# A change to a kernel

A Trainium2 kernel in raw Bass. Each change is traced through the code before it is run; then its result is given, and at the end why.

## The inputs

From the reference program:

~~~python
kernel_name = 'mk_adaln_attn_ffn_d1_seqx_r8_363b51'
~~~

The reference program's inputs, by name, type and shape:

~~~text
x: float32 [128, 32, 256]
itok_B_1_198: int32 [128]
itok_B_0_6: int32 [128]
L0_cond_weights: float32 [200, 32, 32]
L0_attn_W_qkv: float32 [8192, 256]
L0_attn_W_z: float32 [4096, 256]
L0_attn_W_b: float32 [32, 256]
L0_attn_W_a: float32 [32, 256]
L0_attn_conv_w: float32 [8192, 1, 4]
L0_attn_dt_bias: float32 [32]
L0_attn_A_log: float32 [32]
L0_attn_norm_w: float32 [128]
L0_attn_W_out: float32 [256, 4096]
L0_cond2_W: float32 [256, 256]
L0_cond2_A: float32 [8, 16, 256]
L0_cond2_Bm: float32 [8, 256, 16]
L0_cond2_scalings: float32 [8]
L0_ffn_W1: float32 [1024, 256]
L0_ffn_W2: float32 [256, 1024]
L0_ffn_W3: float32 [1024, 256]
~~~

## The kernel

This version passes the check below. Parts that the changes do not touch are left out, as marked.

~~~python
from contextlib import ExitStack
import numpy as np
import concourse.bass as bass
from concourse import mybir
F32 = mybir.dt.float32
F32R = mybir.dt.float32r
I32 = mybir.dt.int32
U32 = mybir.dt.uint32
ALU = mybir.AluOpType
ACT = mybir.ActivationFunctionType
P = 128
B, T, HID = 128, 32, 256
NTOK = B * T
QB = P // T
NQUAD = NTOK // P
CH = 512
NCH = NTOK // CH
QC = CH // P
BC = CH // T
KH = HID // P
NKH, NVH, HD, TAPS = 16, 32, 128, 4
NV = NVH // NKH
# ... lines 23 to 28 left out
AHEAD = 4
EARLY = 2 * NCH + AHEAD
def build_program(nc, x, itok_set, itok_ad, cond_w, w_qk, w_vz, w_o, w_ab, gate_col, norm_w,
                  lora_w, lora_a, lora_b, scal_col, ad_col, w1, w3, w2, had, ident_in, out):
    with ExitStack() as ctx:
        def sb(name, shape, dt=F32):
            return ctx.enter_context(nc.sbuf_tensor(name, shape, dt))
        def sem(name):
# ... lines 37 to 40 left out
        gates_d = nc.dram_tensor("gates_d", [2 * NVH, NTOK], F32, kind="Internal").ap()
        cums_d = nc.dram_tensor("cums_d", [NVH, NTOK], F32, kind="Internal").ap()
        xhi = sb("xhi", [P, KH, NTOK], F32R)
        xlo = sb("xlo", [P, KH, NTOK], F32R)
        acc = sb("acc", [P, NQUAD, HID])
        mixbuf = sb("mixbuf", [P, 8192], F32R)
        solve = sb("solve", [P, T * RW + 2 * NV * T * T])
        mixf = mixbuf[:, :].bitcast(F32)
        mixT = mixf.rearrange("p (v q t) -> p v q t", v=NV, q=NQUAD)
# ... lines 50 to 53 left out
        mix = solve[:, X0:X0 + NV * T * T].rearrange("p (v s t) -> p v s t", v=NV, s=T)
        step_tmp = sb("step_tmp", [P, NV * T * T // 4])
        beta_k_scale = step_tmp[:, 0:NV * T].rearrange("p (v t) -> p v t", v=NV)
        inv_norm = sb("inv_norm", [P, 2, T])
        gk = sb("gk", [P, 2, NV, T])
        beta_out_scale = gk[:, 1]
        ident = sb("ident", [P, P])
        ones = sb("ones", [P, 1])
        half = sb("half", [P, T // 2])
        wqk_in = sb("wqk_in", [P, 4 * P + 8])
# ... lines 64 to 69 stand in the diff
        taps_v = sb("taps_v", [P, NV, TAPS])
        wo_in = sb("wo_in", [P, NV * HID])
        wo_hi = sb("wo_hi", [P, NV, HID], F32R)
        wo_lo = sb("wo_lo", [P, NV, HID], F32R)
        nw = sb("nw", [P, 1])
        conv = sb("conv", [P, 2, CH])
        qkT = sb("qkT", [P, 2, 2, CH])
        y_halves = sb("y_halves", [P, 2, 2, CH], F32R)
        y_hi, y_lo = ([y_halves[:, h, p, :] for p in range(2)] for h in range(2))
        sqq = sb("sqq", [P, CH])
        rows = sb("rows", [P, 2, QC, RW])
        up_0 = qkT[:, 0, 0, :]
        vtok = sb("vtok", [P, CH])
        gateT = sb("gateT", [P, CH])
        conv_half = sb("conv_half", [P, CH])
        ysq = sb("ysq", [P, CH])
        ms = sb("ms", [P, 2, QC])
        rstd = sb("rstd", [P, 2, QC])
        small = sb("small", [P, 8])
        gate_cols = sb("gate_cols", [P, 2])
        idx = sb("idx", [P, 2], I32)
# ... lines 91 to 94 left out
        psRv = psR[:, 0:QC * RW].rearrange("p (q c) -> p q c", c=RW)
        ps_sums = psR[:, QC * RW:QC * RW + QC]
# ... lines 97 to 101 left out
        ld_idx, ld_gath, st_gath, ld_cw, ld_const = map(sem, (
            "ld_idx", "ld_gath", "st_gath", "ld_cw", "ld_const"))
        ld_xs = [sem(f"ld_x_chunk{g}") for g in range(NCH)]
        st_prods = [sem("st_prods_even"), sem("st_prods_odd")]
        zero_cw, cond_mm, cond_hi, cond_lo, gate_mm, gate_ev, wab_split = map(sem, (
            "zero_cw", "cond_mm", "cond_hi", "cond_lo", "gate_mm", "gate_ev", "wab_split"))
        betas_act, st_betas, dve_steps = map(sem, ("betas_act", "st_betas", "dve_steps"))
        g_act, g_abs, g_soft, g_cums, st_cums, consts_set, zero_mix, mask_set = map(sem, (
            "g_act", "g_abs", "g_soft", "g_cums", "st_cums", "consts_set", "zero_mix", "mask_set"))
        ld_wqk, ld_wvz, ld_wo, wqk_high, wvz_high, wqk_ready, wvz_ready = map(sem, (
            "ld_wqk", "ld_wvz", "ld_wo", "wqk_high", "wvz_high", "wqk_ready", "wvz_ready"))
        q_mm, k_mm, q_tap, k_tap, q_conv, k_conv, q_ready, k_ready, qk_chain = map(sem, (
            "q_mm", "k_mm", "q_tap", "k_tap", "q_conv", "k_conv", "q_ready", "k_ready", "qk_chain"))
        q_sq, prod_mm, rows_ev, ld_prods = map(sem, ("q_sq", "prod_mm", "rows_ev", "ld_prods"))
        ld_cums, ld_betas, diff_ready, diff_chain, dec_ready, solve_chain, mix_ready, st_mix, ld_mix = map(sem, (
            "ld_cums", "ld_betas", "diff_ready", "diff_chain", "dec_ready", "solve_chain", "mix_ready", "st_mix", "ld_mix"))
        v_mm, z_mm, v_tap, v_chain, v_conv, v_tr, v_tok, z_ready = map(sem, (
            "v_mm", "z_mm", "v_tap", "v_chain", "v_conv", "v_tr", "v_tok", "z_ready"))
# ... lines 120 to 126 stand in the diff
        x1_copy, x1_tr, x1_high, x1_low, xa_mm, xa_f, xa_high, xa_low, h_mm, h_high, h_low = map(sem, (
            "x1_copy", "x1_tr", "x1_high", "x1_low", "xa_mm", "xa_f", "xa_high", "xa_low", "h_mm", "h_high", "h_low"))
        up_mm, lin_mm, up_act, hid_f, hid_high, hid_low, ff_mm, ff_add, st_out = map(sem, (
            "up_mm", "lin_mm", "up_act", "hid_f", "hid_high", "hid_low", "ff_mm", "ff_add", "st_out"))
        cw_blk = solve[:, 0:NQUAD * P].rearrange("p (q d) -> p q d", d=P)
        gath = solve[:, 4096:4096 + T * T]
        cw = solve[:, 5120:5120 + NQUAD * T].rearrange("p (q d) -> p q d", d=T)
        GG = NCH // 2
        graw = solve[:, E0:E0 + GG * CH]
        gtmp = solve[:, X0:X0 + GG * CH]
        first_of = mixf[:, 0:GG * CH]
        AB = 2 * NVH
        wab_in = wvz_in[:, 0:KH * 3 * AB].rearrange("p (k n) -> p k n", k=KH)
# ... lines 140 to 145 stand in the diff
        w2_in = solve[:, 4096:6144].rearrange("p (j o) -> p j o", j=FT)
        lw_in = wqk_in[:, 0:KH * HID].rearrange("p (k o) -> p k o", k=KH)
        la_in = step_tmp[:, 0:HID].rearrange("p (k o) -> p k o", k=KH)
        lb_in = step_tmp[:, HID:2 * HID]
        hads = wo_in[:, 0:P]
        halves = [xh[:, :, :].rearrange("p k n -> p (k n)") for xh in (xhi, xlo)]
        w1h, w2h, w3h, lah, lbh, x1h, xah = ([h[:, a:b] for h in halves] for a, b in (
            (0, 2048), (2048, 4096), (4096, 6144), (6144, 6400), (6400, 6656), (6656, 7680), (7680, 8192)))
        lwh = [w[:, :, :].rearrange("p a b -> p (a b)") for w in (wqk_hi, wqk_lo)]
# ... lines 155 to 160 left out
        x1c = wvz_in[:, 0:QC * HID].rearrange("p (q h) -> p q h", q=QC)
# ... lines 162 to 169 left out
        waits_stood = sem("waits_stood")
        STEPS = T - 1
        EXP_SLOT = 1
        N_POW = 4
        BEFORE_CAUSE = -1000.0
        FIRST_SPLIT = 18
        BEFORE_STEPS = 1 + N_POW + 2 + 2 + 2 + 2 + 2
        N_PARTS = BEFORE_STEPS + 2 * STEPS + 1
        split_below = {0: FIRST_SPLIT}
        def periods():
            for i in range(NKH):
                n_qk = NCH if i < NKH - 3 else NCH - AHEAD if i == NKH - 3 else 0
# ... lines 182 to 192 left out
        def leave(eng, v0, heads, r):
# ... lines 194 to 197 left out
            rows_ = mix[:, vs, 0:r, r:T]
            return (lambda: eng.tensor_tensor(tmp, dec[:, vs, 0:r, r].unsqueeze(3).broadcast_to([P, heads, r, n]),
                                              mix[:, vs, r, r:T].unsqueeze(2).broadcast_to([P, heads, r, n]), ALU.mult),
                    lambda: eng.tensor_tensor(rows_, rows_, tmp, ALU.subtract))
        TH = T // 2
        prods_kq = prods[:, :, 0:2 * T].rearrange("p s (a t) -> p s a t", a=2)
        def region(h):
            return slice(h * TH, (h + 1) * TH), slice(h * TH, T), T - h * TH
        def start_at_one(eng, *sems):
            for s in sems:
                eng.sem_inc(s, 1)
        def alone(eng):
            eng.sem_inc(waits_stood, 1)
        block = ctx.enter_context(nc.Block())
        @block.sync
        def _(sp):
            xq = x.rearrange("(g q b) c h -> g (b c) q h", q=QC, b=QB)
            def load_x(g):
# ... lines 216 to 228 stand in the diff
            sp.dma_start(wvz_in[:, 0:KH * 3 * AB], w_ab).then_inc(ld_const, 16)
            sp.wait_ge(wqk_ready, 2)
            sp.dma_start(wqk_in[:, :], w_qk[1]).then_inc(ld_wqk, 16)
            sp.wait_ge(wab_split, 1)
            sp.dma_start(wvz_in[:, :], w_vz[0]).then_inc(ld_wvz, 16)
            sp.dma_start(wo_in[:, :], w_o[0]).then_inc(ld_wo, 16)
            beta_v = gates_d[NVH:2 * NVH].rearrange("(k v) (b t) -> k b v t", v=NV, t=T)
            cums_v = cums_d.rearrange("(k v) (b t) -> k b v t", v=NV, t=T)
            def by_head(rows):
                return rows.rearrange("h (n m c) -> m h n c", m=2, c=CH)
            def store_gates(dst, src, row0, done):
                for m in range(2):
                    r0 = m * AB + row0
                    sp.dma_start(by_head(dst)[m], src[r0:r0 + NVH, :].rearrange("h (n c) -> h n c", c=CH)).then_inc(done, 16)
# ... lines 243 to 246 left out
            def products(w0):
                for p in range(2):
                    sp.wait_ge(st_prods[p], (w0 + NCH) * 8 + 16)
            def load_prods(kk):
                sp.dma_start(solve[:, 0:T * RW],
                             prods_d[kk].rearrange("b t w -> b (t w)")).then_inc(ld_prods, 16)
            def store_mix(kk):
                sp.wait_ge(mix_ready, kk + 1)
                sp.dma_start(mix_d[kk].rearrange("b v s t -> b (v s t)"),
# ... lines 256 to 277 stand in the diff
                sp.wait_ge(wo_ready, NV * kk)
                sp.dma_start(wvz_in[:, :], w_vz[kk]).then_inc(ld_wvz, 16)
# ... lines 280 to 289 stand in the diff
            load_betas(0)
            load_qk(2)
            sp.wait_ge(diff_ready, 1)
            load_decays(1)
            load_qk(3)
            store_mix(0)
            sp.wait_ge(zero_mix, 1)
            load_mix_parts(0)
            products(NCH)
# ... lines 299 to 313 left out
            sp.wait_ge(wqk_ready, 2 * NKH)
            sp.wait_ge(wvz_ready, 4 * NKH)
            sp.wait_ge(wo_ready, NV * NKH)
            for dst, src in ((w1_in, w1), (w3_in, w3), (w2_in, w2), (lw_in, lora_w), (la_in, lora_a),
                             (lb_in, lora_b), (hads, had), (adi, itok_ad.partition_broadcast(P)),
                             (small[:, 2:3], scal_col), (small[:, 3:4], ad_col)):
                sp.dma_start(dst, src).then_inc(ld_ffn, 16)
            outq = out.rearrange("(c q b) t h -> c (b t) q h", q=QC, b=QB)
# ... lines 322 to 326 left out
        def _(pool):
# ... lines 328 to 331 left out
            pool.memset(ones[:, :], 1.0)
            pool.memset(half[:, :], -0.5)
            pool.memset(rows[:, :, :, :], 0.0).then_inc(consts_set, 1)
            pool.memset(mixf[:, GG * CH:], 0.0)
            pool.memset(first_of, 1.0).then_inc(mask_set, 1)
            pool.wait_ge(mask_set, 1)
            pool.memset(first_of.rearrange("p (b t) -> p b t", t=T)[:, :, 0:1], 0.0).then_inc(mask_set, 1)
# ... lines 339 to 343 left out
            def qk_rest(n):
                pool.wait_ge(wqk_high, 2 * n + 2)
                pool.tensor_tensor(wqk_lo[:, :, :], wqk_in[:, 0:4 * P].rearrange("p (a b) -> p a b", a=4),
                                   wqk_hi[:, :, :].bitcast(F32), ALU.subtract).then_inc(wqk_ready, 2)
# ... lines 348 to 351 left out
            def qk_rest_half(n, a):
                ks = slice(KH * a, KH * a + KH)
                pool.wait_ge(wqk_high, 2 * n + (a + 1))
                pool.tensor_tensor(wqk_lo[:, ks, :], wqk_in[:, KH * P * a:KH * P * (a + 1)].rearrange("p (a b) -> p a b", a=KH),
                                   wqk_hi[:, ks, :].bitcast(F32), ALU.subtract).then_inc(wqk_ready, 1)
# ... lines 357 to 363 left out
            split(wab_hi, wab_lo, wab_in, wab_split, 1)
            qk_rest(1)
            def solve_parts(kk, base):
# ... lines 367 to 385 left out
                def scale_q(h):
# ... lines 387 to 389 left out
                    link(pool.tensor_tensor(p, p, inv_norm[:, 1, c].unsqueeze(1).broadcast_to([P, TH, w]), ALU.mult))
# ... lines 391 to 397 left out
                def decay_q(h):
# ... lines 399 to 403 left out
                    link(pool.tensor_tensor(mix[:, :, r, c], dec[:, :, r, c],
                                            prods_kq[:, r, 1, c].unsqueeze(1).broadcast_to([P, NV, TH, w]), ALU.mult))
                def decay_k(h):
                    after()
                    r, c, w = region(h)
                    link(pool.tensor_tensor(dec[:, :, r, c], dec[:, :, r, c],
                                            prods_kq[:, r, 0, c].unsqueeze(1).broadcast_to([P, NV, TH, w]), ALU.mult))
                def beta_k(h):
                    after()
                    r, c, w = region(h)
                    link(pool.tensor_tensor(dec[:, :, r, c], dec[:, :, r, c],
                                            beta_k_scale[:, :, c].unsqueeze(2).broadcast_to([P, NV, TH, w]), ALU.mult))
# ... lines 416 to 421 left out
                def beta_out(h):
# ... lines 423 to 426 left out
                    ins = pool.tensor_tensor(mix[:, :, r, c], mix[:, :, r, c],
                                             beta_out_scale[:, :, r].unsqueeze(3).broadcast_to([P, NV, TH, w]), ALU.mult)
# ... lines 429 to 444 left out
            def subtract_decays(kk):
# ... lines 446 to 449 left out
                for h in range(2):
                    r, c, w = region(h)
                    last = pool.tensor_tensor(dec[:, :, r, c], g[:, :, c].unsqueeze(2).broadcast_to([P, NV, TH, w]),
                                              g[:, :, r].unsqueeze(3).broadcast_to([P, NV, TH, w]), ALU.subtract)
                last.then_inc(diff_chain, 1)
            def mask_decays(kk):
                pool.wait_ge(diff_chain, kk + 1)
                alone(pool)
                for h in range(2):
                    for v in range(NV):
                        b = dec[:, v, h * TH:(h + 1) * TH, h * TH:(h + 1) * TH]
                        last = pool.affine_select(out=b, in_=b, compare_op=ALU.is_ge, fill=BEFORE_CAUSE, base=0,
                                                  pattern=[[-1, TH], [1, TH]], channel_multiplier=0)
                last.then_inc(diff_ready, 1)
            def differences(kk):
                subtract_decays(kk)
                mask_decays(kk)
            def rstd_of(u, par):
                pool.wait_ge(ms_ready, u + 1)
                pool.tensor_tensor(rstd[:, par, :], ms[:, par, :], half[:, 0:QC], ALU.pow).then_inc(rstd_ready, 1)
            first_parts = solve_parts(0, 1)
# ... lines 471 to 483 stand in the diff
            def period(i, n_qk, n_before):
                first, last = isinstance(i, int) and i == 0, isinstance(i, int) and i == NKH - 1
                parts, splits_ = [], []
                if not last:
                    parts = solve_parts(i + 1, i * N_PARTS + (1 + N_PARTS))
                    if not (isinstance(i, int) and i == NKH - 2):
                        parts += [(lambda: subtract_decays(i + 2), 3000), (lambda: mask_decays(i + 2), 1900)]
                else:
                    splits_ = list(splits)
# ... lines 493 to 540 left out
            def x1_chunk(c):
                pool.tensor_copy(x1c, acc[:, bass.ds(c * QC, QC), :]).then_inc(x1_copy, 1)
# ... lines 543 to 555 left out
        def _(pe):
# ... lines 557 to 565 left out
            for g in range(NCH):
# ... lines 567 to 570 left out
                for k in range(KH):
                    for q in range(QC):
                        mm = pe.matmul(cond_banks[g % 3][k][:, q * P:(q + 1) * P], acc[:, g * QC + q, k * P:(k + 1) * P],
                                       cw_blk[:, g * QC + q, :], start=True, stop=True)
                mm.then_inc(cond_mm, 1)
            def gates_of(g):
                n, m = g // 2, g % 2
                ps = gate_banks[n % 2]
                if m == 0 and n >= 2:
                    pe.wait_ge(gate_ev, n - 1)
                win = slice(AB - AB * m, 3 * AB - AB * m)
                i = 0
                for k in range(KH):
                    for w, x_ in ((wab_hi, xhi), (wab_lo, xhi), (wab_hi, xlo)):
                        mm = pe.matmul(ps, w[:, k, win], x_[:, k, g * CH:(g + 1) * CH],
                                       start=(m == 0 and i == 0), stop=(m == 1 and i == 3 * KH - 1))
                        i += 1
                if m == 1:
                    mm.then_inc(gate_mm, 1)
            def qk_proj(w, par, c, first):
                for a, bank_, conv_done, mm_done in ((0, qk_banks[par][0], q_conv, q_mm),
                                                     (1, qk_banks[par][1], k_conv, k_mm)):
                    if not first:
                        pe.wait_ge(conv_done, w - 1)
                    three(bank_[:, :], wqk_hi, wqk_lo, KH * a, bass.ds(c, CH)).then_inc(mm_done, 1)
            def prods_of(w, par):
# ... lines 597 to 599 left out
                for q in range(QC):
                    for b in range(QB):
# ... lines 602 to 605 left out
                for q in range(QC):
                    for b in range(QB):
                        t0 = q * P + b * T
                        mm = pe.matmul(psRv[b * T:(b + 1) * T, q, 2 * T:2 * T + 1], sqq[:, t0:t0 + T], ones[:, 0:1],
                                       start=True, stop=True)
                mm.then_inc(prod_mm, 1)
            def stage1(w0, n_ch, first):
                for w in range(w0, w0 + 2):
                    if first:
                        pe.wait_ge(cond_hi, NCH - 1 + w)
# ... lines 616 to 623 stand in the diff
                        gates_of(g)
                    prods_of(w, w % 2)
            def v_proj(u, v, c):
                pe.wait_ge(v_conv, u + 1)
                three(psA[:, :], wvz_hi, wvz_lo, 4 * v, bass.ds(c, CH)).then_inc(v_mm, 1)
            def z_proj(u, v, c):
                pe.wait_ge(z_ready, u + 1)
                three(psB[:, :], wvz_hi, wvz_lo, 4 * v + 2, bass.ds(c, CH)).then_inc(z_mm, 1)
            def qk_half(w, a, c):
# ... lines 633 to 636 left out
                three(psQ[:, :], wqk_hi, wqk_lo, KH * a, bass.ds(c, CH)).then_inc((q_mm, k_mm)[a], 1)
            def turn_v(u, v):
                pe.wait_ge(v_conv, u + 1 + 1)
                pe.wait_ge(v_tok, u + 1)
                for q in range(QC):
                    mm = pe.transpose(psT[:, q * P:(q + 1) * P], conv[:, v, q * P:(q + 1) * P], ident[:, :])
                mm.then_inc(v_tr, 1)
            def sums_of(u):
                pe.wait_ge(y_sq, u + 1)
                pe.wait_ge(ms_ready, u)
                for q in range(QC):
                    for b in range(QB):
                        t0 = q * P + b * T
                        mm = pe.matmul(ps_sums[b * T:(b + 1) * T, q:q + 1], ysq[:, t0:t0 + T], ones[:, 0:1],
                                       start=True, stop=True)
                mm.then_inc(sum_mm, 1)
            def apply_mix(u, v, c):
                pe.wait_ge(v_tok, u + 1 + 1)
                pe.wait_ge(y_low, u + 1)
                for q in range(QC):
                    m0 = v * (NQUAD * P) + c + q * P
# ... lines 658 to 660 left out
            def out_proj(u, v, par):
                pe.wait_ge(acc_done, u + 1)
                pe.wait_ge(y_low, u + 2)
                for q in range(QC):
# ... lines 665 to 668 left out
            def period(i, n_qk, n_before):
                first, last = isinstance(i, int) and i == 0, isinstance(i, int) and i == NKH - 1
                def slot(j):
                    s, c, v = i * NU + j, j // 2, j % 2
                    if j < NU - 1:
                        if j == 0:
                            pe.wait_ge(wvz_ready, i * 4 + 3)
                        v_proj(s + 1, 1 - v, (j + 1) // 2 * CH)
# ... lines 677 to 679 left out
                    if c < n_qk:
                        if c == NCH - AHEAD:
                            pe.wait_ge(wqk_ready, i * 2 + (7 + v))
                        qk_half(i * NCH + (EARLY + c), v, (c + AHEAD) % NCH * CH)
                    turn_v(s, v)
                    if j < NV:
                        pe.wait_ge(wvz_ready, i * 4 + (2, 4)[j])
                    z_proj(s, v, c * CH)
                    done = half_of(i, j, n_qk, n_before)
                    if done and done[1] == 1:
                        pe.wait_ge(ms_ready, s - 1 if not first or j else 0)
                        prods_of(done[0], 0)
                    before = half_of(i, j - 1, n_qk, n_before) if j else None
                    if before and before[1] == 1:
                        pe.wait_ge(rows_ev, before[0] + 2)
# ... lines 695 to 701 stand in the diff
                    if not (first and j == 0):
                        if j in (1, 2):
                            pe.wait_ge(wo_ready, i * NV + j)
                        out_proj(s - 1, 1 - v, 1 - v)
# ... lines 706 to 725 stand in the diff
            pe.wait_ge(ld_ffn, 16 * 10)
            for j in range(FT):
                if j >= 2:
                    pe.wait_ge(had_ev, j - 1)
                pe.matmul((psA, psB)[j % 2][:, 0:HID], hads, w2_in[:, j, :], start=True, stop=True).then_inc(had_mm, 1)
            def three_of(ps, w, m, first=True, last=True):
                n, end = 0, 3 * len(w) - 1
                for a, b in zip(w, m):
                    for x_, y_ in ((0, 0), (1, 0), (0, 1)):
# ... lines 735 to 737 left out
            def turn_x1(c, first):
                pe.wait_ge(x1_copy, c + 1)
                for k, ps in ((0, psT), (1, psO)):
                    if not first:
                        pe.wait_ge(xa_f, c) if k == 0 else pe.wait_ge(x1_low, c * KH)
                    for q in range(QC):
# ... lines 744 to 771 left out
            def down(c, quads):
# ... lines 773 to 779 left out
                if quads[-1] == QC - 1:
# ... lines 781 to 792 left out
            down(NCH - 1, (0, 1))
            down(NCH - 1, (2, 3))
        @block.scalar
        def _(act):
            start_at_one(act, z_ready, v_tok, rows_ev)
            for s in st_prods:
                act.sem_inc(s, 16)
            def qk_high(n):
                act.wait_ge(ld_wqk, (n + 1) * 16)
# ... lines 802 to 807 stand in the diff
                    taps_set, 1)
            def qk_high_half(n, a):
                act.wait_ge(ld_wqk, (n + 1) * 16)
                act.wait_ge((q_mm, k_mm)[a], n * NCH)
# ... lines 812 to 817 stand in the diff
                last = act.activation(cw_blk[32 * b:32 * b + 32, :, 32 * b:32 * b + 32], cw[32 * b:32 * b + 32, :, :], ACT.Copy)
            last.then_inc(zero_cw, 1)
            for g in range(NCH):
                act.wait_ge(cond_mm, g + 1)
                for k in range(KH):
                    last = act.activation(xhi[:, k, g * CH:(g + 1) * CH], cond_banks[g % 3][k], ACT.Copy)
                last.then_inc(cond_hi, 1)
                if g == 1:
                    qk_high(0)
            def gate_out(n):
                if n == 0:
                    act.wait_ge(ld_const, 16 * 4)
                act.wait_ge(gate_mm, n + 1)
                act.activation(graw[:, n * CH:(n + 1) * CH], gate_banks[n % 2], ACT.Identity,
                               bias=gate_cols[:, 0:1]).then_inc(gate_ev, 1)
            def soft_gates():
                act.activation(small[:, 4:5], gate_cols[:, 1:2], ACT.Exp).then_inc(g_act, 1)
                act.wait_ge(g_abs, GG)
                act.activation(gtmp, gtmp, ACT.Exp).then_inc(g_act, 1)
                act.wait_ge(g_act, 2)
                act.activation(gtmp, gtmp, ACT.Ln, bias=1.0).then_inc(g_act, 1)
            def betas():
                act.wait_ge(g_soft, 1)
                act.activation(graw, graw, ACT.Sigmoid).then_inc(betas_act, 1)
            def tap_qk(w, par, first=False):
                for a, mm, tap, rd in ((0, q_mm, q_tap, q_ready), (1, k_mm, k_tap, k_ready)):
                    act.wait_ge(mm, w + 1)
# ... lines 845 to 851 stand in the diff
                for a, cv, rd in ((0, q_conv, q_ready), (1, k_conv, k_ready)):
                    act.wait_ge(cv, w + 1)
                    act.activation(qkT[:, par, 1 - a, :], qk_conv[par][a], ACT.Silu).then_inc(rd, 1)
            def square_q(w, par):
                act.wait_ge(q_ready, w + 1)
                act.activation(sqq[:, :], qkT[:, par, 1, :], ACT.Square).then_inc(q_sq, 1)
            rows_d = prods_d.rearrange("k (c q b) t w -> (k c) (b t) q w", q=QC, b=QB)
            def rows_out(w, par, first):
                act.wait_ge(prod_mm, w + 1)
                if not first:
                    act.wait_ge(st_prods[par], (w - par) * 8 + 16)
                act.activation(rows[:, par, :, 0:2 * T + 1], psRv[:, :, 0:2 * T + 1], ACT.Copy).then_inc(rows_ev, 1)
                act.wait_ge(rows_ev, w + 2)
                act.dma_start(rows_d[w], rows[:, par]).then_inc(st_prods[par], 16)
            def stage1(w0, n_ch, first, behind={}):
                tap_qk(w0, 0, first)
                tap_qk(w0 + 1, 1, first)
                for w in range(w0, w0 + n_ch):
                    silu_qk(w, w % 2, first and w < w0 + 2)
                    if w > w0:
                        rows_out(w - 1, (w - 1) % 2, False)
                    square_q(w, w % 2)
                    if w + 2 < w0 + n_ch:
                        tap_qk(w + 2, w % 2)
                    if w - w0 in behind:
                        behind[w - w0]()
                rows_out(w0 + (n_ch - 1), 1, False)
            def tap_v(u, v):
                act.wait_ge(v_mm, u + 1)
                if not (isinstance(u, int) and u < 2):
                    act.wait_ge(v_tr, u)
                act.activation(conv[:, v, :], psA[:, :], ACT.Copy, scale=taps_v[:, v, TAPS - 1:TAPS]).then_inc(v_tap, 1)
            def tap_half(w, a):
                act.wait_ge((q_mm, k_mm)[a], w + 1)
# ... lines 886 to 889 left out
                act.activation(conv_half[:, :], psQ[:, :], ACT.Copy,
                               scale=taps_qk[:, a, TAPS - 1:TAPS]).then_inc((q_tap, k_tap)[a], 1)
# ... lines 892 to 903 left out
            def y_parts(u, par):
                act.wait_ge(y_ready, u + 1 + 1)
                act.wait_ge(out_mm, u)
                act.activation(y_hi[par], yT, ACT.Copy).then_inc(y_high, 1)
                act.wait_ge(sum_mm, u)
                act.activation(ysq[:, :], yT, ACT.Square).then_inc(y_sq, 1)
            def mean_square(u, par):
                act.wait_ge(sum_mm, u + 1)
                act.activation(ms[:, par, :], ps_sums, ACT.Copy, scale=1.0 / HD, bias=1e-6).then_inc(ms_ready, 1)
            def vz_high(n):
                act.wait_ge(ld_wvz, (n + 1) * 16)
                act.wait_ge(ld_wo, (n + 1) * 16)
                act.activation(taps_v[:, :, :], wvz_in[:, 8 * P:8 * P + 8].rearrange("p (a b) -> p a b", a=2), ACT.Copy)
                act.activation(wo_hi[:, :, :], wo_in[:, :].rearrange("p (v o) -> p v o", v=NV), ACT.Copy, scale=nw[:, 0:1])
                act.activation(wvz_hi[:, :, :], wvz_in[:, 0:8 * P].rearrange("p (a b) -> p a b", a=8),
                               ACT.Copy).then_inc(wvz_high, 4)
            def vz_high_quarter(n, a):
# ... lines 921 to 924 left out
                else:
                    act.wait_ge(v_mm, n * NU - 1 + v)
                    act.wait_ge(v_conv, n * NU + v)
                    act.activation(taps_v[:, v, :], wvz_in[:, 8 * P + TAPS * v:8 * P + TAPS * (v + 1)], ACT.Copy)
                act.activation(wvz_hi[:, KH * a:KH * a + KH, :],
                               wvz_in[:, KH * P * a:KH * P * (a + 1)].rearrange("p (a b) -> p a b", a=KH),
                               ACT.Copy).then_inc(wvz_high, 1)
            def wo_high(n, v):
                act.wait_ge(ld_wo, (n + 1) * 16)
                act.wait_ge(out_mm, n * NU + v)
                act.activation(wo_hi[:, v, :], wo_in[:, v * HID:(v + 1) * HID], ACT.Copy,
                               scale=nw[:, 0:1]).then_inc(wo_split, 1)
            def decay_exp(kk):
                act.wait_ge(diff_ready, kk + 1)
                for h in range(2):
                    r, c, _ = region(h)
                    last = act.activation(dec[:, :, r, c], dec[:, :, r, c], ACT.Exp)
                last.then_inc(dec_ready, 1)
            def period(i, n_qk, n_before):
                first, last = isinstance(i, int) and i == 0, isinstance(i, int) and i == NKH - 1
                def slot(j):
# ... lines 946 to 953 left out
                    if not (last and j == NU - 1):
                        tap_v(s + 1, 1 - v)
# ... lines 956 to 968 left out
                        rows_out(done[0], (EARLY - 1 + c) % 2, False)
                    if not last:
                        for a in {13: (0,), 14: (1, 2), 15: (3,)}.get(j, ()):
                            vz_high_quarter(i + 1, a)
                    if j == EXP_SLOT and not last:
                        decay_exp(i + 1)
                        act.activation(small[0:1, 7:8], small[0:1, 4:5], ACT.Silu)
                    if j == 0 and not first:
                        wo_high(i, 0)
# ... lines 978 to 993 stand in the diff
            for j in range(FT):
                act.wait_ge(had_mm, j + 1)
                if j == 0:
                    act.wait_ge(w_low, 2 * KH)
                act.activation(w2b[:, j, :], (psA, psB)[j % 2][:, 0:HID], ACT.Copy).then_inc(had_ev, 1)
            def x1_highs(c, first):
                for k, ps in ((0, psT), (1, psO)):
                    act.wait_ge(x1_tr, c * KH + (k + 1))
                    if not first:
                        act.wait_ge(h_mm, c)
                    act.activation(x1h[0][:, k, :], ps[:, :], ACT.Copy).then_inc(x1_high, 1)
            def xa_highs(c):
                act.wait_ge(xa_f, c + 1)
                act.activation(xah[0], xa_m, ACT.Copy).then_inc(xa_high, 1)
            def h_highs(c, first):
                for o, ps in ((0, psA), (1, psB)):
# ... lines 1010 to 1012 left out
                    act.activation(hTh[0][:, o, :], ps[:, :], ACT.Copy).then_inc(h_high, 1)
            def up_highs(c, first):
                for m in range(FT + 1):
# ... lines 1016 to 1020 left out
                    if m:
# ... lines 1022 to 1024 left out
                        act.activation(hidh[0][:, m - 1, :], hidf[:, (m - 1) % 2, :], ACT.Copy).then_inc(hid_high, 1)
# ... lines 1026 to 1039 left out
        def _(dve):
# ... lines 1041 to 1046 left out
            for g in range(NCH):
                dve.wait_ge(cond_hi, g + 1)
                for k in range(KH):
                    cols = slice(g * CH, (g + 1) * CH)
# ... lines 1051 to 1053 left out
            def gate_abs(n):
                cols = slice(n * CH, (n + 1) * CH)
                dve.wait_ge(gate_ev, n + 1)
                dve.scalar_tensor_tensor(gtmp[:, cols], graw[:, cols], -1.0, graw[:, cols], ALU.mult,
                                         ALU.min).then_inc(g_abs, 1)
            def gate_sums():
                dve.wait_ge(g_act, 3)
                dve.scalar_tensor_tensor(gtmp, graw, 0.0, gtmp, ALU.max, ALU.add).then_inc(g_soft, 1)
                dve.wait_ge(g_soft, 1)
                dve.wait_ge(mask_set, 2)
# ... lines 1064 to 1069 stand in the diff
                return dve.scalar_tensor_tensor(d, s, w[:, TAPS - 1 - j:TAPS - j], d, ALU.mult, ALU.add)
            def conv_qk(w, par):
                banks, bufs = qk_banks[par], qk_conv[par]
                for n in range(3):
                    for a in range(2):
                        if n == 0:
# ... lines 1076 to 1082 stand in the diff
                for j in (1, 2, 3):
                    if j > 1:
                        dve.wait_ge(v_chain, u * 2 + j)
                    ins = tap(conv[:, v, :], psA, taps_v[:, v, :], j)
                    ins.then_inc(v_chain if j < 3 else v_conv, 1)
            def gate_y(u):
                dve.wait_ge(o_mm, u + 1 + 1)
                dve.wait_ge(z_ready, u + 1 + 1)
                dve.wait_ge(y_low, u + 1)
                dve.tensor_tensor(yT, psO[:, :], gateT[:, :], ALU.mult).then_inc(y_ready, 1)
            def add_out(u, par, quad):
                dve.wait_ge(rstd_ready, u + 1)
                dve.wait_ge(out_mm, u + 1 + 1)
                for q in range(QC):
# ... lines 1097 to 1105 left out
            def wo_rest_half(n, v):
                dve.wait_ge(wo_split, n * NV - NV + v + 1)
                dve.scalar_tensor_tensor(wo_lo[:, v, :], wo_in[:, v * HID:(v + 1) * HID], nw[:, 0:1],
                                         wo_hi[:, v, :].bitcast(F32), ALU.mult, ALU.subtract).then_inc(wo_ready, 1)
            def conv_half_of(w, a):
                dve.wait_ge((q_tap, k_tap)[a], w + 1)
                for n in range(3):
                    if n:
                        dve.wait_ge(qk_chain, w * 4 + (2 * a + n))
                    tap(conv_half[:, :], psQ, taps_qk[:, a, :], n + 1).then_inc(
                        qk_chain if n < 2 else (q_conv, k_conv)[a], 1)
            def help_solve(kk):
                dve.wait_ge(solve_chain, 1 + kk * N_PARTS + BEFORE_STEPS + 2 * (T - split_below[kk]))
# ... lines 1119 to 1125 left out
            def stage1(w0, n_ch):
                for w in range(w0, w0 + n_ch):
                    conv_qk(w, w % 2)
            def period(i, n_qk, n_before):
                first, last = isinstance(i, int) and i == 0, isinstance(i, int) and i == NKH - 1
                def slot(j):
                    s, c, v = i * NU + j, j // 2, j % 2
                    if not (first and j < 2):
                        add_out(s - 2, v, (j - 2) % NU // 2 * QC)
# ... lines 1135 to 1138 left out
                    if j in (1, 2) and not first:
                        wo_rest_half(i, j - 1)
                    if c < n_qk:
                        conv_half_of(i * NCH + (EARLY + c), v)
                    gate_y(s)
                for j in range(NU):
                    slot(j)
            dve.wait_ge(wqk_ready, 2)
            stage1(0, NCH)
# ... lines 1148 to 1157 stand in the diff
            help_solve(0)
            run_periods(dve, period)
            y_rest(NKH * NU - 1, 1)
            add_out(NKH * NU - 2, 0, (NCH - 1) * QC)
            add_out(NKH * NU - 1, 1, (NCH - 1) * QC)
            dve.wait_ge(ld_ffn, 16 * 10)
            dve.wait_ge(z_mm, NKH * NU)
            dve.tensor_copy(adf, adi).then_inc(msk, 1)
            dve.wait_ge(msk, 1)
            dve.tensor_scalar(maskb, adf, small[:, 3:4], small[:, 2:3], ALU.is_equal, ALU.mult).then_inc(msk, 1)
# ... lines 1168 to 1195 left out
            def add_x1(c, quad, first):
# ... lines 1197 to 1199 left out
                dve.tensor_tensor(outs, psWv[:, :, :], acc[:, bass.ds(quad, QC), :], ALU.add).then_inc(ff_add, 1)
# ... lines 1201 to 1228 left out
            with dve.Fori(1, NCH - 1) as c:
# ... lines 1230 to 1233 left out
                add_x1(c, c * QC, False)
            hidden(NCH - 1, False)
            add_x1(NCH - 1, (NCH - 1) * QC, False)
def kernel(x, itok_B_1_198, itok_B_0_6, L0_cond_weights, L0_attn_W_qkv, L0_attn_W_z, L0_attn_W_b, L0_attn_W_a,
# ... lines 1238 to 1246 left out
    taps = np.asarray(L0_attn_conv_w).reshape(-1, HD, TAPS)
# ... lines 1248 to 1252 left out
    tv = taps[2 * kdim:].reshape(NKH, NV, HD, TAPS)
    vz = np.concatenate([wv[:, 0], wzz[:, 0], wv[:, 1], wzz[:, 1], tv[:, 0], tv[:, 1]], axis=2)
    wo = np.asarray(L0_attn_W_out).T.reshape(NKH, NV, HD, HID).transpose(0, 2, 1, 3).reshape(NKH, HD, NV * HID)
    ab = np.concatenate([np.asarray(L0_attn_W_a), np.asarray(L0_attn_W_b)]).T.reshape(KH, P, 2 * NVH).transpose(1, 0, 2)
    wab = np.zeros((P, KH, 6 * NVH), np.float32)
    wab[:, :, 2 * NVH:4 * NVH] = ab
    gcol = np.zeros((2, 2, NVH, 2), np.float32)
# ... lines 1260 to 1262 left out
    had = np.ones((1, 1), np.float32)
# ... lines 1264 to 1291 left out
~~~

## The check

Each version is built for the chip and then run in the instruction-level simulator with its race detector on. The run must end, and the outputs must be finite and agree with the reference within bounds. A version can fail by a data race, a semaphore race, a deadlock, NaN or inf, wrong values, a read of memory that it has not written, or a refusal by the build. The simulator fills memory that was never written with NaN and refuses most reads of bytes that still belong to an earlier tile.

## Change 1, to the kernel above

~~~diff
--- before.py
+++ after.py
@@ -64,6 +64,7 @@
         wqk_hi = sb("wqk_hi", [P, 4, P], F32R)
         wqk_lo = sb("wqk_lo", [P, 4, P], F32R)
         taps_qk = sb("taps_qk", [P, 2, TAPS])
+        taps_next = sb("taps_next", [P, 2, TAPS])
         wvz_in = sb("wvz_in", [P, 8 * P + 8])
         wvz_hi = sb("wvz_hi", [P, 8, P], F32R)
         wvz_lo = sb("wvz_lo", [P, 8, P], F32R)
@@ -120,7 +121,8 @@
         y_high, y_low, wo_ready = map(sem, ("y_high", "y_low", "wo_ready"))
         o_mm, y_ready, y_sq, out_mm, ms_ready, rstd_ready, acc_done = map(sem, (
             "o_mm", "y_ready", "y_sq", "out_mm", "ms_ready", "rstd_ready", "acc_done"))
-        sum_mm, ld_mix_end, wo_split, taps_set = map(sem, ("sum_mm", "ld_mix_end", "wo_split", "taps_set"))
+        sum_mm, ld_mix_second, ld_mix_end, wo_split, taps_set = map(sem, (
+            "sum_mm", "ld_mix_second", "ld_mix_end", "wo_split", "taps_set"))
         ld_ffn, had_mm, had_ev, had_add, w2_ready, w_high, w_low, lora_high, lora_low, msk = map(sem, (
             "ld_ffn", "had_mm", "had_ev", "had_add", "w2_ready", "w_high", "w_low", "lora_high",
             "lora_low", "msk"))
@@ -140,6 +142,8 @@
         wab_hi, wab_lo = (w[:, :, :].rearrange("p a b -> p (a b)")[:, 0:KH * 3 * AB].rearrange("p (k n) -> p k n", k=KH)
                           for w in (wvz_hi, wvz_lo))
         cond_banks = ((psA[:, :], psB[:, :]), (psT[:, :], psO[:, :]), (psW[:, 0:CH], psW[:, CH:2 * CH]))
+        AT_ONCE = NCH + AHEAD
+        taps_early = lambda w: taps_next if w >= 2 * NCH else taps_qk
         gate_banks = (psS[:, :], psW[:, 0:CH])
         w1_in = solve[:, 0:2048].rearrange("p (k n) -> p k n", k=KH)
         w3_in = solve[:, 2048:4096].rearrange("p (k n) -> p k n", k=KH)
@@ -216,13 +220,12 @@
                 sp.dma_start(acc[:, g * QC:(g + 1) * QC, :], xq[g]).then_inc(ld_xs[g], 16)
             sp.dma_start(idx[:, 0:1], itok_set).then_inc(ld_idx, 16)
             load_x(0)
-            load_x(1)
             sp.wait_ge(ld_gath, 16)
             sp.dma_start(gathered_d, gath).then_inc(st_gath, 16)
             sp.dma_start(wqk_in[:, :], w_qk[0]).then_inc(ld_wqk, 16)
             sp.wait_ge(st_gath, 16)
             sp.dma_start(cw, gathered_d.rearrange("(q b) (c d) -> (b c) q d", b=QB, d=T)).then_inc(ld_cw, 16)
-            for g in range(2, NCH):
+            for g in range(1, NCH):
                 load_x(g)
             for dst, src in ((ident[:, :], ident_in), (nw[:, :], norm_w), (gate_cols[:, :], gate_col)):
                 sp.dma_start(dst, src).then_inc(ld_const, 16)
@@ -256,22 +259,22 @@
                              solve[:, X0:X0 + NV * T * T]).then_inc(st_mix, 16)
             def load_mix(kk, q0, q1, loaded):
                 src = mix_d[kk].rearrange("(q b) v s t -> b v s q t", b=QB)
-                for b in range(QB):
-                    for v in range(NV):
+                for v in range(NV):
+                    for b in range(QB):
                         sp.dma_start(mixT[32 * b:32 * b + 32, v, q0:q1, 32 * b:32 * b + 32],
-                                     src[b, v, :, q0:q1]).then_inc(loaded, 16)
+                                     src[b, v, :, q0:q1]).then_inc(loaded[v], 16)
             def load_mix_parts(kk):
                 sp.wait_ge(st_mix, (kk + 1) * 16)
                 if kk:
                     sp.wait_ge(o_mm, kk * NU + 1 - NV)
-                load_mix(kk, 0, NQUAD - QC, ld_mix)
+                load_mix(kk, 0, NQUAD - QC, (ld_mix, ld_mix_second))
                 if kk:
                     sp.wait_ge(o_mm, kk * NU + 1)
-                load_mix(kk, NQUAD - QC, NQUAD, ld_mix_end)
+                load_mix(kk, NQUAD - QC, NQUAD, (ld_mix_end, ld_mix_end))
             def load_qk(n):
                 sp.wait_ge(wqk_ready, 2 * n)
-                if n > 3:
-                    sp.wait_ge(taps_set, 2 * (n - 3))
+                if n > 1:
+                    sp.wait_ge(taps_set, 2 * (n - 1))
                 sp.dma_start(wqk_in[:, :], w_qk[n]).then_inc(ld_wqk, 16)
             def load_vz(kk):
                 sp.wait_ge(wvz_ready, 4 * kk)
@@ -280,10 +283,10 @@
                 sp.dma_start(wo_in[:, :], w_o[kk]).then_inc(ld_wo, 16)
             products(0)
             load_prods(0)
+            sp.wait_ge(betas_act, 1)
+            store_gates(gates_d[NVH:2 * NVH], graw, NVH, st_betas)
             sp.wait_ge(g_cums, 2)
             store_gates(cums_d, gtmp, 0, st_cums)
-            sp.wait_ge(betas_act, 1)
-            store_gates(gates_d[NVH:2 * NVH], graw, NVH, st_betas)
             sp.wait_ge(st_cums, 32)
             load_decays(0)
             sp.wait_ge(st_betas, 32)
@@ -471,13 +474,11 @@
             for n, (piece, _) in enumerate(first_parts):
                 if n == 1 + N_POW + 2:
                     vz_rest(0)
-                    pool.wait_ge(g_cums, 2)
-                    pool.memset(first_of, 0.0).then_inc(zero_mix, 1)
                     pool.wait_ge(st_cums, 32)
-                    pool.memset(mix[:, :, :, :], 0.0)
+                    pool.memset(mix[:, :, TH:T, 0:TH], 0.0)
                     pool.wait_ge(st_betas, 32)
                     differences(0)
-                if n == BEFORE_STEPS + 6:
+                if n == BEFORE_STEPS:
                     qk_rest(2)
                 piece()
             differences(1)
@@ -616,8 +617,12 @@
                         pe.wait_ge(cond_lo, NCH - 1 + w)
                     qk_proj(w, w % 2, (w - w0) * CH, first)
                 for w in range(w0, w0 + n_ch - 2):
-                    qk_proj(w + 2, w % 2, (w + 2 - w0) * CH, False)
+                    if w + 2 == 2 * NCH:
+                        pe.wait_ge(wqk_ready, 6)
+                    qk_proj(w + 2, w % 2, (w + 2) % NCH * CH, False)
                     prods_of(w, w % 2)
+                    if first and 1 <= w <= NCH // 2:
+                        gates_of(w - 1)
             def stage1_end(w0, n_ch, between=()):
                 for w in (w0 + n_ch - 2, w0 + n_ch - 1):
                     for g in between[w - (w0 + n_ch - 2)] if between else ():
@@ -695,7 +700,9 @@
                     if not (first and j == 0):
                         sums_of(s - 1)
                     if j == 0:
-                        pe.wait_ge(ld_mix, (i + 1) * (16 * QB * NV))
+                        pe.wait_ge(ld_mix, (i + 1) * (16 * QB))
+                    if j == 1:
+                        pe.wait_ge(ld_mix_second, (i + 1) * (16 * QB))
                     if j == NU - NV:
                         pe.wait_ge(ld_mix_end, (i + 1) * (16 * QB * NV))
                     apply_mix(s, v, c * CH)
@@ -706,20 +713,17 @@
                 for j in range(NU):
                     slot(j)
             pe.wait_ge(wqk_ready, 2)
+            pe.wait_ge(wab_split, 1)
             stage1(0, NCH, True)
-            pe.wait_ge(wab_split, 1)
-            stage1_end(0, NCH, ((0,), (1, 2)))
-            for g in range(3, NCH):
+            stage1_end(0, NCH, ((4,), (5,)))
+            for g in range(6, NCH):
                 gates_of(g)
             pe.wait_ge(wqk_ready, 4)
-            stage1(NCH, NCH, False)
-            stage1_end(NCH, NCH)
-            pe.wait_ge(wqk_ready, 6)
-            stage1(2 * NCH, AHEAD, False)
+            stage1(NCH, AT_ONCE, False)
             pe.wait_ge(wvz_ready, 4)
             pe.wait_ge(q_conv, EARLY - 1)
             v_proj(0, 0, 0)
-            stage1_end(2 * NCH, AHEAD)
+            stage1_end(NCH, AT_ONCE)
             run_periods(pe, period)
             sums_of(NKH * NU - 1)
             out_proj(NKH * NU - 1, 1, 1)
@@ -802,6 +806,13 @@
                 act.activation(taps_qk[:, :, :], wqk_in[:, 4 * P:4 * P + 8].rearrange("p (a b) -> p a b", a=2), ACT.Copy)
                 act.activation(wqk_hi[:, :, :], wqk_in[:, 0:4 * P].rearrange("p (a b) -> p a b", a=4),
                                ACT.Copy).then_inc(wqk_high, 2)
+            def qk_weights_high(n):
+                act.wait_ge(ld_wqk, (n + 1) * 16)
+                act.wait_ge(k_mm, n * NCH)
+                act.activation(wqk_hi[:, :, :], wqk_in[:, 0:4 * P].rearrange("p (a b) -> p a b", a=4),
+                               ACT.Copy).then_inc(wqk_high, 2)
+            def copy_taps(dst):
+                return act.activation(dst[:, :, :], wqk_in[:, 4 * P:4 * P + 8].rearrange("p (a b) -> p a b", a=2), ACT.Copy)
             def taps_of_half(n, a):
                 act.wait_ge((q_conv, k_conv)[a], n * NCH)
                 act.activation(taps_qk[:, a, :], wqk_in[:, 4 * P + TAPS * a:4 * P + TAPS * (a + 1)], ACT.Copy).then_inc(
@@ -812,6 +823,8 @@
                 act.activation(wqk_hi[:, KH * a:KH * a + KH, :],
                                wqk_in[:, KH * P * a:KH * P * (a + 1)].rearrange("p (a b) -> p a b", a=KH),
                                ACT.Copy).then_inc(wqk_high, 1)
+            act.wait_ge(consts_set, 1)
+            act.activation(small[:, 5:6], ones[:, :], ACT.Copy)
             act.wait_ge(zero_cw, 1)
             act.wait_ge(ld_cw, 16)
             for b in range(2, QB):
@@ -845,7 +858,7 @@
                     if not first:
                         act.wait_ge(rd, w - 1)
                     act.activation(qk_conv[par][a], qk_banks[par][a][:, :], ACT.Copy,
-                                   scale=taps_qk[:, a, TAPS - 1:TAPS]).then_inc(tap, 1)
+                                   scale=taps_early(w)[:, a, TAPS - 1:TAPS]).then_inc(tap, 1)
             def silu_qk(w, par, first):
                 if not first:
                     act.wait_ge(prod_mm, w - 1)
@@ -978,16 +991,18 @@
                 for j in range(NU):
                     slot(j)
             act.wait_ge(consts_set, 1)
-            stage1(0, NCH, True)
-            qk_high(1)
-            for n in range(GG):
+            stage1(0, NCH, True, {3: lambda: gate_out(0), 5: lambda: qk_weights_high(1), 6: lambda: gate_out(1)})
+            copy_taps(taps_qk).then_inc(taps_set, 2)
+            for n in range(2, GG):
                 gate_out(n)
             soft_gates()
             vz_high(0)
             betas()
-            stage1(NCH, NCH, False, {2: lambda: decay_exp(0)})
-            qk_high(2)
-            stage1(2 * NCH, AHEAD, False, {AHEAD - 2: lambda: tap_v(0, 0)})
+            def next_weights():
+                qk_weights_high(2)
+                copy_taps(taps_next)
+            stage1(NCH, AT_ONCE, False, {1: lambda: decay_exp(0), NCH - 3: next_weights, AT_ONCE - 2: lambda: tap_v(0, 0)})
+            copy_taps(taps_qk).then_inc(taps_set, 2)
             run_periods(act, period)
             y_parts(NKH * NU - 1, 1)
             mean_square(NKH * NU - 1, 1)
@@ -1064,6 +1079,7 @@
                 dve.tensor_tensor_scan(gtmp, first_of, gtmp, 0.0, ALU.mult, ALU.add).then_inc(g_cums, 1)
                 dve.wait_ge(g_cums, 1)
                 dve.tensor_scalar(gtmp, gtmp, small[:, 4:5], -1.0, ALU.mult, ALU.mult).then_inc(g_cums, 1)
+                dve.memset(first_of, 0.0).then_inc(zero_mix, 1)
             def tap(dst, ps, w, j):
                 d = dst.rearrange("p (b t) -> p b t", t=T)[:, :, j:T]
                 s = ps[:, :].rearrange("p (b t) -> p b t", t=T)[:, :, 0:T - j]
@@ -1076,7 +1092,7 @@
                             dve.wait_ge((q_tap, k_tap)[a], w + 1)
                         else:
                             dve.wait_ge(qk_chain, w * 4 + (2 * n - 1 + a))
-                        tap(bufs[a], banks[a], taps_qk[:, a, :], n + 1).then_inc(
+                        tap(bufs[a], banks[a], taps_early(w)[:, a, :], n + 1).then_inc(
                             qk_chain if n < 2 else (q_conv, k_conv)[a], 1)
             def conv_v(u, v):
                 dve.wait_ge(v_tap, u + 1)
@@ -1148,10 +1164,7 @@
             for n in range(GG):
                 gate_abs(n)
             gate_sums()
-            dve.wait_ge(wqk_ready, 4)
-            stage1(NCH, NCH)
-            dve.wait_ge(wqk_ready, 6)
-            stage1(2 * NCH, AHEAD)
+            stage1(NCH, AT_ONCE)
             dve.wait_ge(wvz_ready, 4)
             wo_rest()
             conv_v(0, 0)
~~~

### Trace

1. Hunks in order.
 - New SBUF tensor `taps_next`, 32 bytes per partition.
 - `ld_mix_second` is added.
 - `AT_ONCE` = 8+4 = 12, and `taps_early(w)` picks `taps_next` for w >= 16.
 - `load_x(1)` moves behind the `cw` load.
 - `load_mix` loops v outside b and counts per v.
 - `load_qk` waits on `taps_set` from n = 2.
 - The beta store moves before the cums store.
 - Pool loses the `g_cums` wait and the `first_of` memset, zeroes only `mix[:, :, TH:T, 0:TH]`, and runs `qk_rest(2)` at piece `BEFORE_STEPS`.
 - PE: gates move into stage 1, mix waits are split, and two stages merge into `stage1(NCH, AT_ONCE)`.
 - ACT: weights and taps are copied separately, a warm-up goes into `small[:, 5:6]`, and there are new `behind` calls.
 - DVE: `first_of` memset, `taps_early`, and two `wqk_ready` waits removed.

2. Constants: NTOK 4096, NCH 8, QC 4, QB 4, KH 2, GG 4, EARLY 20, NV 2. The space growth is 32 bytes, and the total cannot be formed because declarations are left out.

3. Input loads. Chunk 1 of `acc` is still signalled by its own `ld_xs`. SP's waits before it, `ld_gath` and `st_gath`, show no dependence on chunk 1. The warm-up reads `ones` after `consts_set` 1, and Pool increments that on `rows`, issued after `ones`. No printed line uses column 5 of `small`.

4. Early gates. PE runs w = 0..5 in the first loop. `gates_of(0..3)` runs at w = 1..4, then 4 and 5 in `stage1_end`, then 6 and 7. The order stays 0..7. Does g = 2 overwrite a condition result still in `psW`? PE waits for `cond_hi` 8 and the last `cond_lo` before the second projection (w = 1 gives NCH-1+1 = 8), so those banks are drained. n = 2 waits `gate_ev` 1 and n = 3 waits `gate_ev` 2. `wab_split` is now waited before stage 1, so `wab_hi` and `wab_lo` exist.

5. Accumulation. A gate group stays open over m = 0 and m = 1 with `prods_of` and `qk_proj` in between. A starting matmul clears bits only in its own bank and quadrants, as the Trainium skill's PSUM page states. The declarations of `psS` and `psR` are left out. The old `((0,), (1, 2))` interleaved gates 0 and 1 around products with both projection parities live, which is the same set of banks.

6. ACT against PE in stage 1. `gate_out(0)` at index 3 needs `gate_mm` 1, given by g = 1 in PE's w = 2 trip. `gate_out(1)` at index 6 needs g = 3, from w = 4. PE needs only earlier results there: silu, square and row copies, and the convolutions. `qk_weights_high(1)` at index 5 follows `tap_qk(7)`, which waits `k_mm` 8, and its own wait is `k_mm` 8. PE issues that in its w = 5 trip. All reads of old `wqk_hi` are done, because matmuls complete in program order. No cycle appears.

7. First taps copy. `copy_taps(taps_qk)` runs after `silu_qk(7)`, which waited `k_conv` 8, so DVE's last reads are over. Does `tap_qk(8)` read the copy too early? `wqk_high` was incremented before the copy, so `q_mm` 9 proves nothing. `soft_gates` has `act.wait_ge(g_act, 2)` on a later ACT result, and the ACT queue is strict FIFO. That wait stands between. DVE reads only after `q_tap` 9.

8. Second group. `next_weights` is at index 5, w = 13, after `tap_qk(15)` waited `k_mm` 16. It increments `wqk_high` to 6 and then copies `taps_next` with no increment. The reader `tap_qk(16)` comes at w = 14, after `rows_out(13)`, whose `act.wait_ge(rows_ev, w + 2)` waits for 15: one initial plus rows 0..13. That row copy is issued after `taps_next`, so its completion covers the copy. DVE's read follows `q_tap` 17. Use of `taps_next` runs over w = 16..19 only.

9. PE's `w + 2 == 16` trip waits `wqk_ready` 6 from Pool. Pool's `qk_rest(2)` needs `wqk_high` 6 and the pieces before it. The printed suppliers include `vz_high(0)`, `decay_exp(0)` at w = 9, products 0..7, cums and betas, all before w = 13. Chunk offsets `(w + 2) % NCH` give 2..7 and then 0..3, as wanted. `v_proj(0,0,0)` still waits `q_conv` 19, and `tap_v(0,0)` at index 10 is w = 18, as before.

10. `taps_set` counts. `load_qk(2)` waits 2 (first copy), `load_qk(3)` waits 4 (final copy), and `load_qk(4)` waits 6 (two halves more). Does SP stuck at `load_qk(3)` hang ACT? Behind it are `store_mix(0)`, the mix load and products(8), which PE needs only in the periods. `load_decays(1)` is ahead of it. ACT therefore reaches the final copy.

11. The final copy overwrites `taps_qk` after `silu_qk(19)` waited `k_conv` 20, so there is no live reader. It holds group 2, right for w = 20..23. The next reader is `tap_half(20, 0)`, on the same engine. The Trainium skill's VectorE page warns that a ScalarE accumulator output used as the next op's scale can be stale. Here `tap_v(1, 1)` stands between, but no printed line makes ACT wait on a later ACT completion. Lines 886 to 889 and 956 to 968 are left out, so this stays unproven either way.

12. Gates tail. Betas waits `g_soft` 1, after DVE's read of raw `graw`. SP's wait on `betas_act` first delays only the cums store. DVE's memset of `first_of` follows `dve.wait_ge(g_cums, 1)`, so the scan has finished reading. Pool's ones and the rest of `mixf` are ordered by DVE's `mask_set` 2 wait, and SP waits `zero_mix` 1.

13. Mix zeroing. Is anything of `mix` left unwritten? `decay_q` writes rows 0..15 × columns 0..31 and rows 16..31 × columns 16..31. The memset covers rows 16..31 × columns 0..15. Together that is the full 32 × 32. `st_cums` 32 implies the second `g_cums` increment, so the removed wait is covered.

14. Mix loads. Each v gets 4 DMAs, 64 per period: `ld_mix` for v = 0 and `ld_mix_second` for v = 1. PE waits them at j = 0 and j = 1 before `apply_mix` of that v. `ld_mix_end` still receives 8 × 16 = 128.

15. DVE's removed `wqk_ready` waits guarded tap values. `q_tap` and `k_tap` now cover them, since ACT increments those after reading the same taps.

16. Nothing printed fails. The riskiest new access is the `taps_next` read in `tap_qk(16)`, closed by `act.wait_ge(rows_ev, w + 2)`. The remaining doubt is the final `copy_taps(taps_qk)` before `tap_half(20, 0)`, where a data race would be the failure. The forecast is a pass.

Verdict before the run: it passes the check (chance of passing: 76 in 100).

### Result

The version failed with a data race.

~~~text
RaceCondition: Single-core race (core 0)
READ(taps_qk) without proper synchronization with prior op WRITE(taps_qk) which is Activation instruction #180, but this READ is only synchronized with Activation instructions through #178.
Prior Instruction I-27090 : ACT Activation out=[dt.float32@taps_qk_set:[[8, 128], [1, 8]]] in=[dt.float32@wqk_in_set+512:[[520, 128], [1, 8]], 0, 1, 0] func=ActivationFunctionType.Copy  update:S[taps_set]+=2
Current Instruction I-27095 : ACT Activation wait:S[k_ready]>=20 out=[dt.float32@conv_half_set:[[512, 128], [1, 512]]] in=[dt.float32@psS_set:[[512, 128], [1, 512]], 0, dt.float32@taps_qk_set+3:[[8, 128], [1, 1]], 0] func=ActivationFunctionType.Copy  update:S[q_tap]++1
~~~

## Trying a fix

Steps 11 and 16 name this hazard. I-27090 is the final `copy_taps(taps_qk)`, Activation #180; I-27095 is likely `tap_half(20, 0)`, reading it as scale, synchronized only through #178. A wait for `taps_set` 4, the copy's own count, before `run_periods(act, period)` covers every later reader.

~~~diff
--- before.py
+++ after.py
@@ -1004,4 +1004,5 @@
             stage1(NCH, AT_ONCE, False, {1: lambda: decay_exp(0), NCH - 3: next_weights, AT_ONCE - 2: lambda: tap_v(0, 0)})
             copy_taps(taps_qk).then_inc(taps_set, 2)
+            act.wait_ge(taps_set, 4)
             run_periods(act, period)
             y_parts(NKH * NU - 1, 1)
~~~

The two printed copies into `taps_qk` raise `taps_set` to 4, so the wait ends only once the final copy has completed; the half copies add to it later, in ACT's order after the wait. The copy needs nothing behind the wait, so no cycle appears. No tensor or count changes. What remains is a second fault in the periods, where left-out lines use `taps_set` or the split mix loads. Chance of passing: 87 in 100.

The patched version passed the check.

The run confirms that the wait for `taps_set` 4 removes the reported race and that no second fault shows; the patched version was not run on a chip. It cures the fault and keeps the whole change. ACT now waits for the copy to complete before it enters the periods. The copy could instead stand in the `AT_ONCE - 2` call, where the `rows_ev` wait in `rows_out(18, ...)` would cover it; that was not run.

## Why change 1 failed

The rule comes from the message: issue order on ACT does not order a read after an earlier ACT write; a wait or an explicit drain must show the write complete. In the kernel before the change, `qk_high(2)` copied the taps ahead of the weight copy that increments `wqk_high`, and this reached the reader through `wqk_ready` and `q_mm`.

Chip harm is unclear: the stale `scale` that step 11 cites is an accumulator output, and this is a plain one.

The trace in hindsight. Step 11 reached the exact pair and stated that "no printed line makes ACT wait on a later ACT completion". It then called the place "unproven either way", and step 16 turned that into a forecast of a pass. Step 16 was also wrong to rank the `taps_next` read, which a printed wait covers, as riskier than this read, for which it had no wait to name.

The unchecked part was the chain behind `q_mm` 21. The nearest printed PE waits before that `qk_half` are `wvz_ready`, `v_conv` after `tap_v(0, 0)`, and the earlier `q_conv` 19 and `wqk_ready` 6. All of these come from ACT work issued before the copy. In the failing version's printed code the copy's own increment is waited for only by SP in `load_qk`.

Steps 7 and 8 had applied the right test to the two other copies: each named a wait on an ACT instruction issued after the copy (`g_act` 2, `rows_ev` 15). The third copy had no such printed wait, and that contrast should have decided the forecast.

To carry over. When a same-engine copy is moved behind the instruction whose increment used to cover it, name for each later reader on that engine a wait that needs the copy, or a later compute instruction of that engine, to have completed, or an explicit drain of that engine between copy and reader. If neither such a wait nor a drain can be named, count it as a race.
